# A change to a kernel

A Trainium2 kernel in raw Bass. Each change is traced through the code before it is run; then its result is given, and at the end why.

## The inputs

From the reference program:

~~~python
kernel_name = 'mk_gnn_ffn_d2_gnn_r8_b6f683'
~~~

The reference program's inputs, by name, type and shape:

~~~text
x: float32 [6250, 256]
src: int32 [106250]
dst: int32 [106250]
edge_attr_256: float32 [106250, 256]
edge_weight: float32 [106250]
node_vec1: float32 [6250, 1]
L0_gnn_W1: float32 [256, 128]
L0_gnn_b1: float32 [128]
L0_gnn_W2: float32 [128, 256]
L0_gnn_b2: float32 [256]
L0_ffn_router_w1: float32 [256, 128]
L0_ffn_router_b1: float32 [128]
L0_ffn_router_w2: float32 [128, 6]
L0_ffn_router_b2: float32 [6]
L0_ffn_expert_w1: float32 [6, 256, 256]
L0_ffn_expert_b1: float32 [6, 256]
L0_ffn_expert_w2: float32 [6, 256, 256]
L0_ffn_expert_b2: float32 [6, 256]
L0_ffn_expert_w3: float32 [6, 256, 256]
L0_ffn_expert_b3: float32 [6, 256]
L1_gnn_W_dense: float32 [256, 256]
L1_gnn_b_dense: float32 [256]
L1_gnn_W_edge: float32 [256, 256]
L1_gnn_b_edge: float32 [256]
L1_gnn_W_out: float32 [256, 256]
L1_gnn_b_out: float32 [256]
L1_ffn_gamma: float32 [256]
L1_ffn_beta: float32 [256]
L1_ffn_Wr: float32 [256, 8]
L1_ffn_br: float32 [8]
L1_ffn_W1: float32 [8, 256, 512]
L1_ffn_b1: float32 [8, 512]
L1_ffn_W2: float32 [8, 512, 256]
L1_ffn_b2: float32 [8, 256]
~~~

## The kernel

This version passes the check below. Parts that the changes do not touch are left out, as marked.

~~~python
import concourse.bass as bass
from concourse import mybir
from contextlib import ExitStack
import numpy as np
FP32 = mybir.dt.float32
BF16 = mybir.dt.bfloat16
I32 = mybir.dt.int32
U32 = mybir.dt.uint32
ALU = mybir.AluOpType
ACT = mybir.ActivationFunctionType
AX = mybir.AxisListType
P = 128
D = 256
KD = D // P
HID = 128
N = 6250
T = 52
NP = T * P
TG = 4
G = T // TG
GN = TG * P
# ... lines 22 to 41 left out
HALF = SLOT // 2
ROWS = (2 * N // SLOT + E1) * SLOT
FILLED = IT * SLOT
SG = 4
ZMAX = 20.0
LN2 = 0.6931471805599453
def take(eng, semaphore, n=1):
    eng.wait_ge(semaphore, n)
    eng.sem_inc(semaphore, -n)
# ... lines 51 to 64 left out
class Chip:
    def __init__(self, nc, ctx, io):
# ... lines 67 to 76 left out
        self.ident = sb("ident_sb", [P, P])
# ... lines 78 to 103 left out
def stage_setup(nc, c):
    io = c.io
    with ExitStack() as ctx:
        sb = lambda name, shape, dt=FP32: ctx.enter_context(nc.sbuf_tensor(name, shape, dt))
        sem = ctx.enter_context(Signals(nc))
# ... lines 109 to 125 left out
        def _(sp):
# ... lines 127 to 131 left out
            sp.dma_start(c.ident[:], io["ident"]).then_inc(x_in, 16)
# ... lines 133 to 177 left out
def stage_deviation(nc, c, name, moments=False):
    with ExitStack() as ctx:
        sb = lambda n, shape: ctx.enter_context(nc.sbuf_tensor(f"{name}_{n}", shape, FP32))
        sem = ctx.enter_context(Signals(nc, name + "_"))
# ... lines 182 to 186 left out
        def _(dve):
            if moments:
                with dve.Fori(0, G) as g:
# ... lines 190 to 193 left out
            link(dve, nc.vector.tensor_tensor(dev[:], c.rstd[:], c.rstd[:], ALU.mult), own)
            link(dve, nc.vector.scalar_tensor_tensor(dev[:], c.mv[:, :, 1], EPS, dev[:], ALU.add, ALU.mult), own)
            link(dve, nc.vector.tensor_scalar(dev[:], dev[:], -0.5, 1.5, ALU.mult, ALU.add), own)
            nc.vector.tensor_tensor(c.rstd[:], c.rstd[:], dev[:], ALU.mult)
        @block.scalar
        def _(act):
            act.wait_ge(mv_ready, 1)
            act.activation(dev[:], c.mv[:, :, 1], ACT.Sqrt, bias=c.eps[:]).then_inc(dev_done, 1)
def tokens(a, g, h):
    return a[..., bass.ds(g * GN + h * (GN // 2), GN // 2)]
def normalise(dve, nc, c, xn, g, h, xn_ready):
    for s in range(2):
        tile = bass.ds(g * TG + 2 * h + s, 1)
        last = nc.vector.tensor_scalar(xn[:, s, :], c.x[:, tile, :].rearrange("p a d -> p (a d)"),
                                       c.mv[:, tile, 0], c.rstd[:, tile], ALU.subtract, ALU.mult)
    last.then_inc(xn_ready, 1)
def transpose_half(nc, c, out, xn):
    for k in range(KD):
        for s in range(2):
            last = nc.tensor.transpose(out[:, k, s * P:(s + 1) * P], xn[:, s, k * P:(k + 1) * P], c.ident[:])
    return last
def store_rows(sp, table, g, h, rows, rows_ready, rows_out):
    take(sp, rows_ready[h])
    sp.dma_start(table[bass.ds(g * GN + h * (GN // 2), GN // 2), :].rearrange("(s p) d -> p s d", p=P),
                 rows[h][:]).then_inc(rows_out[h], 16)
def stage_support(nc, c):
    io = c.io
    with ExitStack() as ctx:
        sb = lambda name, shape, dt=FP32: ctx.enter_context(nc.sbuf_tensor(name, shape, dt))
        pb = lambda name, shape: ctx.enter_context(nc.psum_tensor(name, shape, FP32))
        sem = ctx.enter_context(Signals(nc))
        sem2 = lambda name: [sem(f"{name}{h}") for h in range(2)]
        w1 = sb("gw1", [P, KD, HID])
        xn = [sb(f"s_xn{h}", [P, 2, D]) for h in range(2)]
        xt = [sb(f"s_xt{h}", [P, KD, 2 * P]) for h in range(2)]
        rows = [sb(f"s_rows{h}", [P, 2, HID]) for h in range(2)]
        ps_t = [pb(f"s_pt{h}", [P, KD, 2 * P]) for h in range(2)]
        ps_y = [pb(f"s_py{h}", [P, 2, HID]) for h in range(2)]
        w_in = sem("s_w_in")
        xn_ready, pt_ready, xt_ready = sem2("s_xn_ready"), sem2("s_pt_ready"), sem2("s_xt_ready")
        py_ready, rows_ready = sem2("s_py_ready"), sem2("s_rows_ready")
        rows_out = sem2("s_rows_out")
        block = ctx.enter_context(nc.Block())
        @block.sync
        def _(sp):
            sp.dma_start(w1[:], io["g_w1"]).then_inc(w_in, 16)
            with sp.Fori(0, G) as g:
                for h in range(2):
                    store_rows(sp, c.t1, g, h, rows, rows_ready, rows_out)
# ... lines 243 to 245 left out
        def _(dve):
            dve.sem_inc(rows_out[0], 16)
            dve.sem_inc(rows_out[1], 16)
            with dve.Fori(0, G) as g:
                for h in range(2):
                    normalise(dve, nc, c, xn[h], g, h, xn_ready[h])
                for h in range(2):
                    take(dve, py_ready[h])
                    take(dve, rows_out[h], 16)
                    nc.vector.tensor_copy(rows[h][:], ps_y[h][:]).then_inc(rows_ready[h], 1)
        @block.scalar
        def _(act):
            with act.Fori(0, G) as g:
                for h in range(2):
                    take(act, pt_ready[h])
                    act.copy(xt[h][:], ps_t[h][:]).then_inc(xt_ready[h], 1)
        @block.tensor
        def _(pe):
            pe.wait_ge(w_in, 16)
            with pe.Fori(0, G) as g:
                for h in range(2):
                    take(pe, xn_ready[h])
                    transpose_half(nc, c, ps_t[h], xn[h]).then_inc(pt_ready[h], 1)
                for h in range(2):
                    take(pe, xt_ready[h])
                    for s in range(2):
                        for k in range(KD):
                            last = pe.matmul(ps_y[h][:, s, :], xt[h][:, k, s * P:(s + 1) * P], w1[:, k, :],
                                             start=k == 0, stop=k == KD - 1)
                    last.then_inc(py_ready[h], 1)
def stage_conv(nc, c, part, table):
    io, name = c.io, f"conv{part}"
    with ExitStack() as ctx:
        sb = lambda n, shape, dt=FP32: ctx.enter_context(nc.sbuf_tensor(f"{name}_{n}", shape, dt))
        pb = lambda n, shape: ctx.enter_context(nc.psum_tensor(f"{name}_{n}", shape, FP32))
        sem = ctx.enter_context(Signals(nc, name + "_"))
# ... lines 282 to 287 left out
        bias, parts, ones = bias_buffers(sb)
# ... lines 289 to 303 left out
        w_in, parts_ready = sem("w_in"), sem("parts_ready")
# ... lines 305 to 311 left out
        def _(sp):
# ... lines 313 to 319 left out
            sp.dma_start(we[:], io["l_we"]).then_inc(w_in, 16)
            sp.dma_start(bias[0][:], io["l_be"]).then_inc(w_in, 16)
# ... lines 322 to 348 left out
        def _(dve):
# ... lines 350 to 353 left out
            def mish_end(r):
                take(dve, q_ready[r])
                take(dve, neg_out[r], 16)
                link(dve, nc.vector.scalar_tensor_tensor(neg[r][:], q[r][:], -1.0, ps_z[r][:], ALU.add, ALU.mult), neg_own)
                dve.sem_inc(z_free[r], 1)
                dve.sem_inc(neg_ready[r], 1)
            def add(i, s):
# ... lines 361 to 363 left out
                link(dve, nc.vector.tensor_tensor(here, here, ps[s % 2][:], ALU.add), own)
# ... lines 365 to 368 left out
            def one_hots(i, half):
                part_of = lambda a: a[:, bass.ds(i * (SLOTS * CG) + half * HALF_COLS, HALF_COLS)].unsqueeze(2).to_broadcast([P, HALF_COLS, W])
                link(dve, nc.vector.tensor_tensor(hot[half][:], c.iota[:].unsqueeze(1).to_broadcast([P, HALF_COLS, W]), part_of(rel), ALU.is_equal), own)
                nc.vector.tensor_tensor(hot[half][:], hot[half][:], part_of(c.weight), ALU.mult).then_inc(hot_ready[half], 1)
            def step(i, first, final):
                for r in range(MISH):
                    for s in BEFORE[r]:
                        add(i, s)
                        if s % 3 == 2 and not final:
                            indices(i + 1, s // 3)
                    mish_begin(r)
                    if r and not final:
                        one_hots(i + 1, r - 1)
                    if r or not first:
                        mish_end((r - 1) % MISH)
# ... lines 384 to 395 left out
            dve.wait_ge(w_in, 32)
            split_bias(dve, nc, c, bias, parts, own)
            dve.sem_inc(parts_ready, 2)
            with dve.Fori(0, load_passes(dve)) as k:
# ... lines 400 to 402 left out
                step(0, True, False)
                with dve.Fori(1, IT - 1) as i:
                    step(i, False, False)
                step(IT - 1, False, True)
                mish_end(MISH - 1)
                nc.vector.tensor_scalar(rel[:], rel[:], -float(W), None, ALU.add)
                link(dve, nc.vector.tensor_scalar(window[:], window[:], float(W), float(NP), ALU.add, ALU.min), own)
# ... lines 410 to 453 left out
def stage_hidden(nc, c):
    io = c.io
    with ExitStack() as ctx:
        sb = lambda name, shape, dt=FP32: ctx.enter_context(nc.sbuf_tensor(name, shape, dt))
        sem = ctx.enter_context(Signals(nc))
        sem2 = lambda name: [sem(f"{name}{h}") for h in range(2)]
        b1 = sb("gb1", [P, 1])
        hid = [sb(f"h_hid{h}", [P, 2 * P]) for h in range(2)]
        rows = [sb(f"h_rows{h}", [P, 2, HID]) for h in range(2)]
        ps = [ctx.enter_context(nc.psum_tensor(f"h_ps{h}", [P, 2, HID], FP32)) for h in range(2)]
        b_in, own = sem("h_b_in"), sem("h_own")
        hid_ready, ps_ready, ps_free = sem2("h_hid_ready"), sem2("h_ps_ready"), sem2("h_ps_free")
        rows_ready, rows_out = sem2("h_rows_ready"), sem2("h_rows_out")
        block = ctx.enter_context(nc.Block())
        @block.sync
        def _(sp):
            sp.dma_start(b1[:], io["g_b1"]).then_inc(b_in, 16)
            with sp.Fori(0, G) as g:
                for h in range(2):
                    store_rows(sp, c.t2, g, h, rows, rows_ready, rows_out)
# ... lines 474 to 476 left out
        def _(act):
# ... lines 478 to 480 left out
            with act.Fori(0, G) as g:
                for h in range(2):
                    take(act, ps_free[h])
                    act.activation(hid[h][:], tokens(c.feat[:, 0, :], g, h), ACT.Relu, bias=b1[:]).then_inc(hid_ready[h], 1)
        @block.tensor
        def _(pe):
            with pe.Fori(0, G) as g:
                for h in range(2):
                    take(pe, hid_ready[h])
                    for s in range(2):
                        last = pe.transpose(ps[h][:, s, :], hid[h][:, s * P:(s + 1) * P], c.ident[:])
                    last.then_inc(ps_ready[h], 1)
        @block.vector
        def _(dve):
            dve.sem_inc(rows_out[0], 16)
            dve.sem_inc(rows_out[1], 16)
            with dve.Fori(0, G) as g:
                for h in range(2):
                    take(dve, ps_ready[h])
                    take(dve, rows_out[h], 16)
                    link(dve, nc.vector.tensor_copy(rows[h][:], ps[h][:]), own)
                    dve.sem_inc(rows_ready[h], 1)
                    dve.sem_inc(ps_free[h], 1)
def stage_convolved(nc, c):
    io = c.io
    with ExitStack() as ctx:
        sb = lambda name, shape, dt=FP32: ctx.enter_context(nc.sbuf_tensor(name, shape, dt))
        sem = ctx.enter_context(Signals(nc))
        sem2 = lambda name: [sem(f"{name}{h}") for h in range(2)]
# ... lines 510 to 512 left out
        w_in = sem("c_w_in")
        own = sem("c_own")
        moments = Moments(nc, c, lambda n, shape: sb("c_" + n, shape), sem)
        sums_ready, ps_ready, ps_free = sem2("c_sums_ready"), sem2("c_ps_ready"), sem2("c_ps_free")
        block = ctx.enter_context(nc.Block())
        @block.sync
        def _(sp):
            sp.dma_start(w2[:], io["g_w2"]).then_inc(w_in, 16)
            sp.dma_start(b2[:], io["g_b2"]).then_inc(w_in, 16)
        @block.scalar
        def _(act):
            act.sem_inc(ps_free[0], 1)
            act.sem_inc(ps_free[1], 1)
            with act.Fori(0, G) as g:
                for h in range(2):
                    take(act, ps_free[h])
                    act.copy(sums[h][:], tokens(c.feat[:, 0, :], g, h)).then_inc(sums_ready[h], 1)
        @block.tensor
        def _(pe):
            pe.wait_ge(w_in, 32)
            with pe.Fori(0, G) as g:
# ... lines 534 to 539 left out
        def _(dve):
            dve.wait_ge(w_in, 32)
            with dve.Fori(0, G) as g:
                for h in range(2):
                    x = c.x[:, bass.ds(g * TG + 2 * h, 2), :]
                    link(dve, nc.vector.tensor_tensor(x, x, b2[:].unsqueeze(1).to_broadcast([P, 2, D]), ALU.add), own)
                    take(dve, ps_ready[h])
                    link(dve, nc.vector.tensor_tensor(x, x, ps[h][:], ALU.add), own)
                    dve.sem_inc(ps_free[h], 1)
                moments.of(dve, g)
def stage_route(nc, c, mix):
    io, name = c.io, f"r{mix}"
    experts = (E0, E1)[mix]
    with ExitStack() as ctx:
        sb = lambda n, shape, dt=FP32: ctx.enter_context(nc.sbuf_tensor(f"{name}_{n}", shape, dt))
        pb = lambda n, shape: ctx.enter_context(nc.psum_tensor(f"{name}_{n}", shape, FP32))
        sem = ctx.enter_context(Signals(nc, name + "_"))
        sem2 = lambda n: [sem(f"{n}{h}") for h in range(2)]
        if mix == 0:
            w1, b1 = sb("w1", [P, KD, P]), sb("b1", [P, 1])
            hid = [sb(f"hid{h}", [P, 2 * P]) for h in range(2)]
            w2 = sb("w2", [P, E0])
        else:
            gamma, beta, w2 = sb("gamma", [P, KD]), sb("beta", [P, KD]), sb("w2", [P, KD, E1])
        xt = [sb(f"xt{h}", [P, KD, 2 * P]) for h in range(2)]
        b2 = sb("b2", [P, experts])
        iota8, real, before, ones = sb("iota8", [P, 8]), sb("real", [P, NT]), sb("before", [P, P]), sb("ones", [P, P])
        xn = [sb(f"xn{h}", [P, 2, D]) for h in range(2)]
# ... lines 568 to 572 left out
        at = sb("at", [P, NT, 2])
        gap, share = sb("gap", [P, NT]), sb("share", [P, NT])
        is_nth = [sb(f"is_nth{n}", [P, NT, 8]) for n in range(2)]
        chosen = sb("chosen", [P, NT, 8])
        upto = [sb(f"upto{n}", [P, NT, 8]) for n in range(2)]
        place, picked, row = sb("place", [P, NT, 8]), sb("picked", [P, NT, 8]), sb("row", [P, NT])
        filled, filled_i, slots_i = sb("filled", [P, 8]), sb("filled_i", [P, 8], I32), sb("slots_i", [P, 8], I32)
        slots_f, start_f = sb("slots_f", [P, 8]), sb("start_f", [P, 8])
        slots_upto = [sb(f"slots_upto{n}", [P, 8]) for n in range(2)]
        ps_rank, ps_all = pb("rank", [P, 64, 8]), pb("all", [P, 64, 8])
        ps_t = [pb(f"pt{h}", [P, KD, 2 * P]) for h in range(2)]
        ps_h = [pb(f"ph{h}", [P, 2 * P]) for h in range(2)]
# ... lines 585 to 590 stand in the diff
        block = ctx.enter_context(nc.Block())
        loads = ([(w1, "r0_w1"), (b1, "r0_b1"), (w2, "r0_w2"), (b2, "r0_b2")] if mix == 0 else
                 [(gamma, "r1_gamma"), (beta, "r1_beta"), (w2, "r1_w2"), (b2, "r1_b2")])
        loads += [(iota8, "iota8"), (real, "real"), (before, "before")]
        @block.sync
        def _(sp):
            for tile, key in loads:
                sp.dma_start(tile[:], io[key]).then_inc(w_in, 16)
        @block.vector
        def _(dve):
            def running_sum(bufs, size, cut):
                now, step = 0, 1
                while step < size:
                    a, b = bufs[now], bufs[1 - now]
                    nc.vector.tensor_copy(cut(b, 0, step), cut(a, 0, step))
                    link(dve, nc.vector.tensor_tensor(cut(b, step, size), cut(a, step, size), cut(a, 0, size - step), ALU.add), own)
                    now, step = 1 - now, 2 * step
                return bufs[now]
# ... lines 609 to 621 stand in the diff
                link(dve, nc.vector.tensor_reduce(top[:], some, AX.X, ALU.max), own)
                nc.vector.tensor_tensor(some, some, wide(top[:]), ALU.subtract).then_inc(shifted_ready, 1)
                take(dve, exp_ready)
                link(dve, nc.vector.tensor_reduce(total[:], some, AX.X, ALU.add), own)
                link(dve, nc.vector.reciprocal(total[:], total[:]), own)
                link(dve, nc.vector.tensor_tensor(some, some, wide(total[:]), ALU.mult), own)
            for t in range(NT):
                last = nc.vector.max(best[:, t, :], logit[:, t, :])
            link(dve, last, own)
            nc.vector.tensor_tensor(gap[:], best[:, :, 1], best[:, :, 0], ALU.subtract).then_inc(gap_ready, 1)
            for t in range(NT):
# ... lines 633 to 639 left out
            link(dve, nc.vector.tensor_tensor(chosen[:], is_nth[0][:], is_nth[1][:], ALU.add), own)
            nc.vector.tensor_tensor(chosen[:], chosen[:], over(real[:]), ALU.mult).then_inc(chosen_ready, 1)
# ... lines 642 to 645 left out
            nc.vector.tensor_tensor(c.gate[:, :, 1], gap[:], share[:], ALU.mult)
# ... lines 647 to 649 left out
            link(dve, nc.vector.tensor_scalar(filled[:], upto_t[:, NT - 1, :], 1.0, float(SLOT - 1), ALU.max, ALU.add), own)
# ... lines 651 to 654 left out
            link(dve, nc.vector.tensor_copy(slots_upto[0][:], slots_i[:]), own)
            slots_e = running_sum(slots_upto, 8, lambda a, i, j: a[:, i:j])
            link(dve, nc.vector.tensor_tensor(start_f[:], slots_e[:], slots_f[:], ALU.subtract), own)
            link(dve, nc.vector.tensor_scalar(start_f[:], start_f[:], float(SLOT), None, ALU.mult), own)
            nc.vector.tensor_copy(c.start[:], start_f[0:1, :])
            link(dve, nc.vector.tensor_tensor(place[:], upto_t[:], ps_all[:, 0:NT, :], ALU.subtract), own)
            link(dve, nc.vector.tensor_tensor(place[:], place[:], ps_rank[:, 0:NT, :], ALU.add), own)
            link(dve, nc.vector.tensor_tensor(place[:], place[:], start_f[:].unsqueeze(1).to_broadcast([P, NT, 8]), ALU.add), own)
            for n in range(2):
                link(dve, nc.vector.tensor_tensor(picked[:], is_nth[n][:], place[:], ALU.mult), own)
                link(dve, nc.vector.tensor_reduce(row[:], picked[:], AX.X, ALU.add), own)
# ... lines 666 to 675 stand in the diff
                        for k in range(KD):
# ... lines 677 to 717 stand in the diff
            pe.matmul(ps_all[:, 0:NT, :].rearrange("p t e -> p (t e)"), ones[:], flat, start=True, stop=True).then_inc(rank_ready, 1)
def stage_scatter(nc, c, mix):
    name = f"sc{mix}"
    steps = WHOLE // (2 * SG)
    with ExitStack() as ctx:
        sb = lambda n, shape, dt=FP32: ctx.enter_context(nc.sbuf_tensor(f"{name}_{n}", shape, dt))
        sem = ctx.enter_context(Signals(nc, name + "_"))
        xn = [sb(f"xn{r}", [P, SG, D]) for r in range(2)]
        idx = [sb(f"idx{r}", [P, SG, 2], I32) for r in range(2)]
        xn_ready, idx_ready = [sem(f"xn_ready{r}") for r in range(2)], sem("idx_ready")
        scattered = [nc.alloc_semaphore(f"{name}_scattered{r}") for r in range(2)]
# ... lines 729 to 732 left out
        def _(dve):
            def rows(i, r):
                for s in range(SG):
                    tile = bass.ds(i * (2 * SG) + r * SG + s, 1)
                    last = nc.vector.tensor_scalar(xn[r][:, s, :], c.x[:, tile, :].rearrange("p a d -> p (a d)"),
                                                   c.mv[:, tile, 0], c.rstd[:, tile], ALU.subtract, ALU.mult)
                last.then_inc(xn_ready[r], 1)
            for r in range(2):
                rows(0, r)
            with dve.Fori(1, steps) as i:
                for r in range(2):
                    dve.wait_ge(scattered[r], i * per_step)
                    rows(i, r)
            dve.wait_ge(scattered[0], steps * per_step)
            nc.vector.tensor_scalar(xn[0][:, 0, :], c.x[:, WHOLE, :], c.mv[:, WHOLE, 0:1], c.rstd[:, WHOLE:WHOLE + 1],
                                    ALU.subtract, ALU.mult).then_inc(xn_ready[0], 1)
# ... lines 749 to 751 left out
        def _(pool):
            def scatter(r, s, rows):
                for n in range(2):
                    pool.indirect_dma_start(
                        c.rows_d[:, :], bass.IndirectOffsetOnAxis(ap=idx[r][0:rows, s, n:n + 1], axis=0),
                        xn[r][0:rows, s, :], None,
                    ).then_inc(scattered[r], 16)
            with pool.Fori(0, steps) as i:
                for r in range(2):
                    take(pool, xn_ready[r])
# ... lines 762 to 765 left out
            take(pool, xn_ready[0])
# ... lines 767 to 769 left out
def stage_combine(nc, c, mix):
    name = f"cb{mix}"
    steps = WHOLE // (2 * SG)
    with ExitStack() as ctx:
        sb = lambda n, shape, dt=FP32: ctx.enter_context(nc.sbuf_tensor(f"{name}_{n}", shape, dt))
        sem = ctx.enter_context(Signals(nc, name + "_"))
        outs = [sb(f"outs{r}", [P, SG, 2, D]) for r in range(2)]
        idx = [sb(f"idx{r}", [P, SG, 2], I32) for r in range(2)]
        moments = Moments(nc, c, sb, sem) if mix == 0 else None
# ... lines 779 to 784 left out
        def _(pool):
            def gather(r, s, rows):
                for n in range(2):
                    pool.indirect_dma_start(
                        outs[r][0:rows, s, n, :], None, c.outs_d[:, :],
                        bass.IndirectOffsetOnAxis(ap=idx[r][0:rows, s, n:n + 1], axis=0),
# ... lines 791 to 805 left out
        def _(dve):
            with dve.Fori(0, steps) as i:
                for r in range(2):
                    dve.wait_ge(gathered[r], i * per_step + per_step)
                    for n in range(2):
                        for s in range(SG):
                            tile = bass.ds(i * (2 * SG) + r * SG + s, 1)
                            x = c.x[:, tile, :].rearrange("p a d -> p (a d)")
                            last = nc.vector.scalar_tensor_tensor(x, outs[r][:, s, n, :], c.gate[:, tile, n], x, ALU.mult, ALU.add)
                        link(dve, last, own)
                    dve.sem_inc(outs_free[r], 1)
                    if mix == 0:
# ... lines 818 to 820 left out
            for n in range(2):
                link(dve, nc.vector.scalar_tensor_tensor(x, outs[0][0:last_rows, 0, n, :], c.gate[0:last_rows, WHOLE, n:n + 1], x,
                                                         ALU.mult, ALU.add), own)
            if mix == 0:
                moments.of(dve, G - 1)
def stage_experts(nc, c, mix):
    io, name = c.io, f"e{mix}"
    experts = (E0, E1)[mix]
    hm = (KD, HM)[mix]
    with ExitStack() as ctx:
        sb = lambda n, shape, dt=FP32: ctx.enter_context(nc.sbuf_tensor(f"{name}_{n}", shape, dt))
        pb = lambda n, shape: ctx.enter_context(nc.psum_tensor(f"{name}_{n}", shape, FP32))
        sem = ctx.enter_context(Signals(nc, name + "_"))
        sem2 = lambda n: [sem(f"{n}{h}") for h in range(2)]
# ... lines 835 to 837 left out
        if mix == 0:
            w_mid, b_mid = [sb(f"w_mid{e}", [P, KD, D]) for e in range(E0)], sb("b_mid", [P, E0, KD])
            mid = [sb(f"mid{h}", [P, KD, HALF]) for h in range(2)]
            ps_m = [pb(f"pm{h}", [P, KD, HALF]) for h in range(2)]
        else:
            gamma, beta = sb("gamma", [P, KD]), sb("beta", [P, KD])
        rows = [sb(f"rows{h}", [P, 2, D]) for h in range(2)]
        xt = [sb(f"xt{h}", [P, KD, HALF]) for h in range(2)]
        hid = [sb(f"hid{h}", [P, hm, HALF]) for h in range(2)]
        outs = [sb(f"outs{h}", [P, 2, D]) for h in range(2)]
        ps_t = [pb(f"pt{h}", [P, KD, HALF]) for h in range(2)]
        ps_h = [pb(f"ph{h}", [P, hm, HALF]) for h in range(2)]
# ... lines 850 to 856 stand in the diff
        small = [(b_first, f"m{mix}_b1"), (b_last, f"m{mix}_blast")]
        small += [(b_mid, "m0_b2")] if mix == 0 else [(gamma, "r1_gamma"), (beta, "r1_beta")]
        layers = [(w_first, "m0_w1"), (w_mid, "m0_w2"), (w_last, "m0_w3")] if mix == 0 else [(w_first, "m1_w1"), (w_last, "m1_w2")]
        def slots(eng, e):
            return eng.value_load(c.slots[0:1, e:e + 1], min_val=1, max_val=-(-N // SLOT))
        def half_rows(table, start, j, h):
            at = nc.s_assert_within(start + j * SLOT, 0, ROWS - SLOT, skip_runtime_bounds_check_because="the slots of all experts fit in ROWS")
            return table[bass.ds(at + h * HALF, HALF), :].rearrange("(s p) d -> p s d", p=P)
        @block.gpsimd
        def _(pool):
            for e in range(experts):
                for w, key in layers:
                    pool.dma_start(w[e][:], io[key][e]).then_inc(w_in[e], 16)
        @block.sync
        def _(sp):
            for tile, key in small:
                sp.dma_start(tile[:], io[key]).then_inc(b_in, 16)
            for h in range(2):
                sp.sem_inc(rows_free[h], 1)
            for e in range(experts):
                start = sp.value_load(c.start[0:1, e:e + 1], min_val=0, max_val=ROWS - SLOT)
                with sp.Fori(0, slots(sp, e)) as j:
                    for h in range(2):
                        take(sp, rows_free[h])
                        sp.dma_start(rows[h][:], half_rows(c.rows_d, start, j, h)).then_inc(rows_in[h], 16)
        @block.tensor
        def _(pe):
            def layer(out, w, given, blocks):
                for m in range(blocks):
                    for k in range(KD):
                        last = pe.matmul(out[:, m, :], w[:, k, m * P:(m + 1) * P], given[:, k, :], start=k == 0, stop=k == KD - 1)
                return last
            for e in range(experts):
                pe.wait_ge(w_in[e], 16 * len(layers))
# ... lines 891 to 899 stand in the diff
                            take(pe, hid_ready[h])
                            layer(ps_m[h], w_mid[e], hid[h], KD).then_inc(pm_ready[h], 1)
                    given, ready = (mid, mid_ready) if mix == 0 else (hid, hid_ready)
                    for h in range(2):
                        take(pe, ready[h])
                        for s in range(2):
                            for k in range(hm):
                                last = pe.matmul(ps_y[h][:, s, :], given[h][:, k, s * P:(s + 1) * P], w_last[e][:, k, :],
                                                 start=k == 0, stop=k == hm - 1)
                        last.then_inc(py_ready[h], 1)
        @block.scalar
        def _(act):
            act.wait_ge(b_in, 16 * len(small))
            for e in range(experts):
# ... lines 914 to 919 stand in the diff
                        last.then_inc(hid_ready[h], 1)
                    for h in range(2):
                        take(act, outs_ready[h])
                        act.dma_start(half_rows(c.outs_d, start, j, h), outs[h][:]).then_inc(outs_out[h], 16)
            for h in range(2):
                act.wait_ge(outs_out[h], 16)
        @block.vector
        def _(dve):
            for h in range(2):
                dve.sem_inc(outs_out[h], 16)
            dve.wait_ge(b_in, 16 * len(small))
# ... lines 931 to 944 stand in the diff
                            take(dve, pm_ready[h])
                            for m in range(KD):
                                last = nc.vector.tensor_scalar(mid[h][:, m, :], ps_m[h][:, m, :], b_mid[:, e, m:m + 1], 0.0,
                                                               ALU.add, ALU.max)
                            last.then_inc(mid_ready[h], 1)
                    for h in range(2):
                        take(dve, py_ready[h])
                        take(dve, outs_out[h], 16)
                        nc.vector.tensor_tensor(outs[h][:], ps_y[h][:], b_last[:, e, :].unsqueeze(1).to_broadcast([P, 2, D]),
                                                ALU.add).then_inc(outs_ready[h], 1)
def split_bias(dve, nc, c, bias, parts, own):
    b, high, rest, total = bias
    link(dve, nc.vector.tensor_copy(high[:], b[:]), own)
    link(dve, nc.vector.tensor_scalar(total[:], high[:], c.ident[0:3, 0:1], None, ALU.mult), own)
    link(dve, nc.vector.tensor_tensor(rest[:], b[:], high[:], ALU.subtract), own)
    for row in (1, 2):
        link(dve, nc.vector.tensor_copy(high[:], rest[:]), own)
        link(dve, nc.vector.scalar_tensor_tensor(total[:], high[:], c.ident[0:3, row:row + 1], total[:], ALU.mult, ALU.add), own)
        link(dve, nc.vector.tensor_tensor(rest[:], rest[:], high[:], ALU.subtract), own)
    link(dve, nc.vector.tensor_copy(parts[:], total[:]), own)
def bias_buffers(sb):
    return ((sb("bias", [3, D]), sb("bias_high", [3, D], BF16), sb("bias_rest", [3, D]), sb("bias_total", [3, D])),
            sb("bias_parts", [3, D], BF16), sb("ones3", [3, P], BF16))
def mish_factor(act, q, ln2, own, ready):
    link(act, act.activation(q, q, ACT.Exp), own)
    link(act, act.activation(q, q, ACT.Square, bias=1.0), own)
    link(act, act.activation(q, q, ACT.Ln, bias=1.0), own)
    act.activation(q, q, ACT.Exp, scale=-1.0, bias=ln2[:]).then_inc(ready, 1)
def log_exp_table(act):
    act.preload_act_table_set("natural_log_exp_and_others")
def stage_node_mish(nc, c):
    io = c.io
    with ExitStack() as ctx:
        sb = lambda n, shape, dt=FP32: ctx.enter_context(nc.sbuf_tensor(f"n_{n}", shape, dt))
        pb = lambda n, shape: ctx.enter_context(nc.psum_tensor(f"n_{n}", shape, FP32))
        sem = ctx.enter_context(Signals(nc, "n_"))
        sem2 = lambda n: [sem(f"{n}{h}") for h in range(2)]
        wd = sb("wd", [P, KD, D])
        bias, parts, ones = bias_buffers(sb)
        ln2 = sb("ln2", [P, 1])
        xn = [sb(f"xn{h}", [P, 2, D]) for h in range(2)]
        xt = [sb(f"xt{h}", [P, KD, 2 * P]) for h in range(2)]
        q = [sb(f"q{h}", [P, 2, D]) for h in range(2)]
        rows = [sb(f"rows{h}", [P, 2, D]) for h in range(2)]
        ps_t = [pb(f"pt{h}", [P, KD, 2 * P]) for h in range(2)]
        ps_y = [pb(f"py{h}", [P, 2, D]) for h in range(2)]
        ps_u = [pb(f"pu{h}", [P, KD, 2 * P]) for h in range(2)]
        w_in, own, act_own, parts_ready = sem("w_in"), sem("own"), sem("act_own"), sem("parts_ready")
        xn_ready, pt_ready, xt_ready, py_ready = sem2("xn_ready"), sem2("pt_ready"), sem2("xt_ready"), sem2("py_ready")
        z_ready, q_ready, rows_ready, rows_pe = sem2("z_ready"), sem2("q_ready"), sem2("rows_ready"), sem2("rows_pe")
        pu_ready, rows_out, py_free = sem2("pu_ready"), sem2("rows_out"), sem2("py_free")
        block = ctx.enter_context(nc.Block())
        @block.sync
        def _(sp):
            sp.dma_start(wd[:], io["l_wd"]).then_inc(w_in, 16)
            sp.dma_start(bias[0][:], io["l_bd"]).then_inc(w_in, 16)
            with sp.Fori(0, G) as g:
                for h in range(2):
                    store_rows(sp, c.t3, g, h, rows, rows_ready, rows_out)
# ... lines 1004 to 1006 left out
        def _(dve):
            def finish(h):
                take(dve, q_ready[h])
                link(dve, nc.vector.tensor_scalar(q[h][:], q[h][:], -1.0, 1.0, ALU.mult, ALU.add), own)
                take(dve, rows_out[h], 16)
                link(dve, nc.vector.tensor_tensor(rows[h][:], q[h][:], ps_y[h][:], ALU.mult), own)
# ... lines 1013 to 1018 left out
            def step(g, h, first, final):
                take(dve, py_ready[h])
                nc.vector.tensor_scalar(q[h][:], ps_y[h][:], ZMAX, None, ALU.min).then_inc(z_ready[h], 1)
                if not final:
                    normalise(dve, nc, c, xn[h], g + 1, h, xn_ready[h])
                if h or not first:
                    finish(1 - h)
                if not first:
                    keep(g - 1, h)
# ... lines 1028 to 1032 left out
            dve.wait_ge(w_in, 32)
            split_bias(dve, nc, c, bias, parts, own)
            dve.sem_inc(parts_ready, 2)
            for h in range(2):
                normalise(dve, nc, c, xn[h], 0, h, xn_ready[h])
            for h in range(2):
                step(0, h, True, False)
            with dve.Fori(1, G - 1) as g:
                for h in range(2):
                    step(g, h, False, False)
            for h in range(2):
                step(G - 1, h, False, True)
            finish(1)
            keep(G - 1, 0)
            keep(G - 1, 1)
        @block.scalar
        def _(act):
            def evacuate(h):
                take(act, pt_ready[h])
                act.copy(xt[h][:], ps_t[h][:]).then_inc(xt_ready[h], 1)
            def step(h, final):
                if not (final and h):
                    evacuate(1 - h)
                take(act, z_ready[h])
                mish_factor(act, q[h][:], ln2, act_own, q_ready[h])
            act.wait_ge(parts_ready, 1)
            log_exp_table(act)
            evacuate(0)
            with act.Fori(0, G - 1) as g:
                for h in range(2):
                    step(h, False)
            for h in range(2):
                step(h, True)
        @block.tensor
        def _(pe):
            def turn(h):
                take(pe, xn_ready[h])
                transpose_half(nc, c, ps_t[h], xn[h]).then_inc(pt_ready[h], 1)
            def turn_back(h):
                take(pe, rows_pe[h])
                transpose_half(nc, c, ps_u[h], rows[h]).then_inc(pu_ready[h], 1)
            def step(h, first, final):
                if not (final and h):
                    turn(1 - h)
                take(pe, xt_ready[h])
                take(pe, py_free[h])
                for s in range(2):
                    for k in range(KD):
                        pe.matmul(ps_y[h][:, s, :], xt[h][:, k, s * P:(s + 1) * P], wd[:, k, :], start=k == 0, stop=False)
                    last = pe.matmul(ps_y[h][:, s, :], ones[:], parts[:], start=False, stop=True)
                last.then_inc(py_ready[h], 1)
                if not first:
                    turn_back(h)
            pe.wait_ge(parts_ready, 1)
            turn(0)
            for h in range(2):
                step(h, True, False)
            with pe.Fori(1, G - 1) as g:
                for h in range(2):
                    step(h, False, False)
            for h in range(2):
                step(h, False, True)
            turn_back(0)
            turn_back(1)
def stage_edges(nc, c):
    RING = 3
    with ExitStack() as ctx:
        sb = lambda n, shape, dt=FP32: ctx.enter_context(nc.sbuf_tensor(f"x_{n}", shape, dt))
        pb = lambda n, shape: ctx.enter_context(nc.psum_tensor(f"x_{n}", shape, FP32))
        sem = ctx.enter_context(Signals(nc, "x_"))
# ... lines 1103 to 1154 left out
        def _(act):
            with act.Fori(0, load_passes(act)) as k:
                with act.Fori(0, IT) as i:
                    for s in range(SLOTS):
                        take(act, own)
                        act.activation(node[s][:], node[s][:], ACT.Relu).then_inc(msg_ready, 1)
        @block.vector
        def _(dve):
# ... lines 1163 to 1169 left out
            def add(i, s):
# ... lines 1171 to 1174 left out
                link(dve, nc.vector.tensor_tensor(here, here, ps_a[s % RING][:], ALU.add), add_own)
# ... lines 1176 to 1178 left out
            def step(k, i, final):
                for s in range(SLOTS):
                    message(k, i, s)
                    add(i if s else i - 1, (s - 1) % SLOTS)
                    if s == 0:
                        indices(i, 1)
                    if s == 3 and not final:
                        indices(i + 1, 0)
            nc.vector.tensor_copy(rel[:], c.dstrel[:])
            link(dve, nc.vector.tensor_copy(window[:], c.base[:]), add_own)
            with dve.Fori(0, load_passes(dve)) as k:
                indices(0, 0)
                indices(0, 1)
                for s in range(SLOTS):
                    message(k, 0, s)
                    if s:
                        add(0, s - 1)
                    if s == 3:
                        indices(1, 0)
                with dve.Fori(1, IT - 1) as i:
                    step(k, i, False)
                step(k, IT - 1, True)
                add(IT - 1, SLOTS - 1)
                nc.vector.tensor_scalar(rel[:], rel[:], -float(W), None, ALU.add)
                link(dve, nc.vector.tensor_scalar(window[:], window[:], float(W), float(NP), ALU.add, ALU.min), add_own)
def stage_node_out(nc, c):
    io = c.io
    with ExitStack() as ctx:
        sb = lambda n, shape, dt=FP32: ctx.enter_context(nc.sbuf_tensor(f"o_{n}", shape, dt))
        sem = ctx.enter_context(Signals(nc, "o_"))
        sem2 = lambda name: [sem(f"{name}{n}") for n in range(2)]
        wo = sb("wo", [P, KD, D])
        bias, parts, ones = bias_buffers(sb)
        ln2 = sb("ln2", [P, 1])
        xt = [sb(f"xt{n}", [P, KD, GN]) for n in range(2)]
        q = [sb(f"q{n}", [P, TG, D]) for n in range(2)]
        ps_y = [ctx.enter_context(nc.psum_tensor(f"o_py{n}", [P, TG, D], FP32)) for n in range(2)]
        w_in, own, act_own, parts_ready = sem("w_in"), sem("own"), sem("act_own"), sem("parts_ready")
        moments = Moments(nc, c, sb, sem)
        py_free = sem2("py_free")
        xt_ready, xt_free, py_ready, z_ready, q_ready = sem2("xt_ready"), sem2("xt_free"), sem2("py_ready"), sem2("z_ready"), sem2("q_ready")
        block = ctx.enter_context(nc.Block())
        @block.sync
        def _(sp):
            sp.dma_start(wo[:], io["l_wo"]).then_inc(w_in, 16)
            sp.dma_start(bias[0][:], io["l_bo"]).then_inc(w_in, 16)
        @block.gpsimd
        def _(pool):
            def copy(g, n):
                take(pool, xt_free[n])
                nc.gpsimd.tensor_copy(xt[n][:], c.feat[:, :, bass.ds(g * GN, GN)]).then_inc(xt_ready[n], 1)
            for n in range(2):
                pool.sem_inc(xt_free[n], 1)
            with pool.Fori(0, G // 2) as i:
                for n in range(2):
                    copy(i * 2 + n, n)
            copy(G - 1, 0)
        @block.tensor
        def _(pe):
            def product(n):
                take(pe, xt_ready[n])
                take(pe, py_free[n])
                for s in range(TG):
                    for k in range(KD):
                        pe.matmul(ps_y[n][:, s, :], xt[n][:, k, s * P:(s + 1) * P], wo[:, k, :], start=k == 0, stop=False)
# ... lines 1244 to 1246 left out
            with pe.Fori(0, G // 2) as i:
# ... lines 1248 to 1251 left out
        def _(act):
# ... lines 1253 to 1257 left out
            with act.Fori(0, G // 2) as i:
# ... lines 1259 to 1262 left out
        def _(dve):
            def begin(n):
                take(dve, py_ready[n])
                dve.sem_inc(xt_free[n], 1)
                nc.vector.tensor_scalar(q[n][:], ps_y[n][:], ZMAX, None, ALU.min).then_inc(z_ready[n], 1)
            def finish(g, n):
                x = c.x[:, bass.ds(g * TG, TG), :]
                take(dve, q_ready[n])
                link(dve, nc.vector.scalar_tensor_tensor(q[n][:], q[n][:], -1.0, ps_y[n][:], ALU.add, ALU.mult), own)
# ... lines 1272 to 1278 left out
            dve.wait_ge(w_in, 32)
            split_bias(dve, nc, c, bias, parts, own)
# ... lines 1281 to 1284 left out
            with dve.Fori(1, G // 2) as i:
# ... lines 1286 to 1290 left out
            finish(G - 2, 1)
            finish(G - 1, 0)
# ... lines 1293 to 1324 left out
def kernel(**inp):
# ... lines 1326 to 1336 left out
    arrays = {
# ... lines 1338 to 1343 left out
        "ident": np.eye(P, dtype=np.float32),
# ... lines 1345 to 1383 left out
~~~

## The check

Each version is built for the chip and then run in the instruction-level simulator with its race detector on. The run must end, and the outputs must be finite and agree with the reference within bounds. A version can fail by a data race, a semaphore race, a deadlock, NaN or inf, wrong values, a read of memory that it has not written, or a refusal by the build. The simulator fills memory that was never written with NaN and refuses most reads of bytes that still belong to an earlier tile.

## Change 1, to the kernel above

~~~diff
--- before.py
+++ after.py
@@ -585,6 +585,7 @@
         ps_l = [pb(f"pl{h}", [P, 2, 8]) for h in range(2)]
         w_in, own = sem("w_in"), sem("own")
         xn_ready, pt_ready, xt_ready = sem2("xn_ready"), sem2("pt_ready"), sem2("xt_ready")
+        xn_free, xt_free, pl_free = sem2("xn_free"), sem2("xt_free"), sem2("pl_free")
         ph_ready, hid_ready, pl_ready = sem2("ph_ready"), sem2("hid_ready"), sem2("pl_ready")
         shifted_ready, exp_ready, gap_ready, gap_exp = sem("shifted_ready"), sem("exp_ready"), sem("gap_ready"), sem("gap_exp")
         chosen_ready, rank_ready = sem("chosen_ready"), sem("rank_ready")
@@ -609,13 +610,23 @@
             nc.vector.memset(logit[:], -1e30)
             nc.vector.memset(ones[:], 1.0)
             dve.wait_ge(w_in, 16 * len(loads))
-            with dve.Fori(0, G) as g:
-                for h in range(2):
-                    normalise(dve, nc, c, xn[h], g, h, xn_ready[h])
+            def logits(g):
                 for h in range(2):
                     take(dve, pl_ready[h])
+                    if mix == 1:
+                        dve.sem_inc(xt_free[h], 1)
                     link(dve, nc.vector.tensor_tensor(logit[:, bass.ds(g * TG + 2 * h, 2), 0:experts], ps_l[h][:, :, 0:experts],
                                                       b2[:].unsqueeze(1).to_broadcast([P, 2, experts]), ALU.add), own)
+                    dve.sem_inc(pl_free[h], 1)
+            for h in range(2):
+                dve.sem_inc(pl_free[h], 1)
+                normalise(dve, nc, c, xn[h], 0, h, xn_ready[h])
+            with dve.Fori(0, G - 1) as g:
+                for h in range(2):
+                    take(dve, xn_free[h])
+                    normalise(dve, nc, c, xn[h], g + 1, h, xn_ready[h])
+                logits(g)
+            logits(G - 1)
             if mix == 0:
                 some = logit[:, :, 0:experts]
                 wide = lambda ap: ap.unsqueeze(2).to_broadcast([P, T, experts])
@@ -666,10 +677,12 @@
                 nc.vector.tensor_copy(c.row[:, :, n], row[:])
         @block.scalar
         def _(act):
-            act.wait_ge(w_in, 16 * len(loads))
-            with act.Fori(0, G) as g:
+            def evacuate():
                 for h in range(2):
                     take(act, pt_ready[h])
+                    act.sem_inc(xn_free[h], 1)
+                    if mix == 1:
+                        take(act, xt_free[h])
                     if mix == 0:
                         last = act.copy(xt[h][:], ps_t[h][:])
                     else:
@@ -677,41 +690,57 @@
                             last = act.activation(xt[h][:, k, :], ps_t[h][:, k, :], ACT.Identity,
                                                   scale=gamma[:, k:k + 1], bias=beta[:, k:k + 1])
                     last.then_inc(xt_ready[h], 1)
+            def hidden():
+                for h in range(2):
+                    take(act, ph_ready[h])
+                    act.activation(hid[h][:], ps_h[h][:], ACT.Relu, bias=b1[:]).then_inc(hid_ready[h], 1)
+            act.wait_ge(w_in, 16 * len(loads))
+            if mix == 1:
+                for h in range(2):
+                    act.sem_inc(xt_free[h], 1)
+            evacuate()
+            with act.Fori(0, G - 1) as g:
                 if mix == 0:
-                    for h in range(2):
-                        take(act, ph_ready[h])
-                        act.activation(hid[h][:], ps_h[h][:], ACT.Relu, bias=b1[:]).then_inc(hid_ready[h], 1)
+                    hidden()
+                evacuate()
             if mix == 0:
+                hidden()
                 take(act, shifted_ready)
                 act.activation(logit[:, :, 0:experts], logit[:, :, 0:experts], ACT.Exp).then_inc(exp_ready, 1)
             take(act, gap_ready)
             act.activation(gap[:], gap[:], ACT.Exp).then_inc(gap_exp, 1)
         @block.tensor
         def _(pe):
-            pe.wait_ge(w_in, 16 * len(loads))
-            with pe.Fori(0, G) as g:
+            def turn():
                 for h in range(2):
                     take(pe, xn_ready[h])
                     transpose_half(nc, c, ps_t[h], xn[h]).then_inc(pt_ready[h], 1)
-                if mix == 0:
-                    for h in range(2):
-                        take(pe, xt_ready[h])
+            def step(final):
+                for h in range(2):
+                    take(pe, xt_ready[h])
+                    if mix == 0:
                         for k in range(KD):
                             last = pe.matmul(ps_h[h][:], w1[:, k, :], xt[h][:, k, :], start=k == 0, stop=k == KD - 1)
                         last.then_inc(ph_ready[h], 1)
-                    for h in range(2):
+                if not final:
+                    turn()
+                for h in range(2):
+                    if mix == 0:
                         take(pe, hid_ready[h])
-                        for s in range(2):
+                    take(pe, pl_free[h])
+                    for s in range(2):
+                        if mix == 0:
                             last = pe.matmul(ps_l[h][:, s, 0:E0], hid[h][:, s * P:(s + 1) * P], w2[:], start=True, stop=True)
-                        last.then_inc(pl_ready[h], 1)
-                else:
-                    for h in range(2):
-                        take(pe, xt_ready[h])
-                        for s in range(2):
+                        else:
                             for k in range(KD):
                                 last = pe.matmul(ps_l[h][:, s, 0:E1], xt[h][:, k, s * P:(s + 1) * P], w2[:, k, :],
                                                  start=k == 0, stop=k == KD - 1)
-                        last.then_inc(pl_ready[h], 1)
+                    last.then_inc(pl_ready[h], 1)
+            pe.wait_ge(w_in, 16 * len(loads))
+            turn()
+            with pe.Fori(0, G - 1) as g:
+                step(False)
+            step(True)
             take(pe, chosen_ready)
             flat = chosen[:].rearrange("p t e -> p (t e)")
             pe.matmul(ps_rank[:, 0:NT, :].rearrange("p t e -> p (t e)"), before[:], flat, start=True, stop=True)
@@ -850,7 +879,8 @@
         ps_y = [pb(f"py{h}", [P, 2, D]) for h in range(2)]
         b_in = sem("b_in")
         w_in = [sem(f"w_in{e}") for e in range(experts)]
-        rows_in, rows_free, pt_ready, xt_ready = sem2("rows_in"), sem2("rows_free"), sem2("pt_ready"), sem2("xt_ready")
+        rows_in, rows_free, xt_ready = sem2("rows_in"), sem2("rows_free"), sem2("xt_ready")
+        pt_ready = [[sem(f"pt_ready{h}_{k}") for k in range(KD)] for h in range(2)]
         ph_ready, hid_ready, pm_ready, mid_ready = sem2("ph_ready"), sem2("hid_ready"), sem2("pm_ready"), sem2("mid_ready")
         py_ready, outs_ready, outs_out = sem2("py_ready"), sem2("outs_ready"), sem2("outs_out")
         block = ctx.enter_context(nc.Block())
@@ -891,9 +921,12 @@
                 with pe.Fori(0, slots(pe, e)) as j:
                     for h in range(2):
                         take(pe, rows_in[h], 16)
-                        transpose_half(nc, c, ps_t[h], rows[h]).then_inc(pt_ready[h], 1)
+                        for k in range(KD):
+                            for s in range(2):
+                                last = pe.transpose(ps_t[h][:, k, s * P:(s + 1) * P], rows[h][:, s, k * P:(k + 1) * P], c.ident[:])
+                            last.then_inc(pt_ready[h][k], 1)
                     for h in range(2):
-                        take(pe, xt_ready[h])
+                        take(pe, xt_ready[h], KD)
                         layer(ps_h[h], w_first[e], xt[h], hm).then_inc(ph_ready[h], 1)
                     if mix == 0:
                         for h in range(2):
@@ -914,6 +947,14 @@
                 start = act.value_load(c.start[0:1, e:e + 1], min_val=0, max_val=ROWS - SLOT)
                 with act.Fori(0, slots(act, e)) as j:
                     for h in range(2):
+                        take(act, pt_ready[h][1])
+                        act.sem_inc(rows_free[h], 1)
+                        if mix == 0:
+                            last = act.copy(xt[h][:, 1, :], ps_t[h][:, 1, :])
+                        else:
+                            last = act.activation(xt[h][:, 1, :], ps_t[h][:, 1, :], ACT.Identity, scale=gamma[:, 1:2], bias=beta[:, 1:2])
+                        last.then_inc(xt_ready[h], 1)
+                    for h in range(2):
                         take(act, ph_ready[h])
                         for m in range(hm):
                             last = act.activation(hid[h][:, m, :], ps_h[h][:, m, :], (ACT.Relu, ACT.Gelu)[mix], bias=b_first[:, e, m:m + 1])
@@ -931,14 +972,12 @@
             for e in range(experts):
                 with dve.Fori(0, slots(dve, e)) as j:
                     for h in range(2):
-                        take(dve, pt_ready[h])
-                        dve.sem_inc(rows_free[h], 1)
+                        take(dve, pt_ready[h][0])
                         if mix == 0:
-                            last = nc.vector.tensor_copy(xt[h][:], ps_t[h][:])
+                            last = nc.vector.tensor_copy(xt[h][:, 0, :], ps_t[h][:, 0, :])
                         else:
-                            for k in range(KD):
-                                last = nc.vector.tensor_scalar(xt[h][:, k, :], ps_t[h][:, k, :], gamma[:, k:k + 1], beta[:, k:k + 1],
-                                                               ALU.mult, ALU.add)
+                            last = nc.vector.tensor_scalar(xt[h][:, 0, :], ps_t[h][:, 0, :], gamma[:, 0:1], beta[:, 0:1],
+                                                           ALU.mult, ALU.add)
                         last.then_inc(xt_ready[h], 1)
                     if mix == 0:
                         for h in range(2):
~~~

### Trace

1. Hunks in order.
- Route: six new semaphores, `xn_free`, `xt_free` and `pl_free`, two halves each.
- Route vector: first `normalise` peeled, loop of G-1 = 12 trips, `logits(g)` after `normalise(g + 1)`, tail `logits(G - 1)`.
- Route scalar: `evacuate` and `hidden`, first evacuation peeled.
- Route tensor: `turn` and `step(final)`, with the next group's transposes between the two matmul groups.
- Experts: `pt_ready` becomes four semaphores, indexed [h][k].
- Experts tensor: one increment per k; `take(pe, xt_ready[h], KD)`.
- Experts scalar: evacuates k=1 and now frees `rows[h]`.
- Experts vector: evacuates only k=0.

2. Route trip counts, with T=52, TG=4, G=13. Vector normalises group 0 and then 1 to 12: 13. Scalar evacuates 1 + 12, and `hidden()` runs 12 + 1. Tensor turns 1 + 12, and steps 12 + 1. `logits` runs 12 + 1. All match. Vector takes `xn_free[h]` 12 times against 13 increments, and `pl_free` starts at 1 and gets 13 against 13 takes; each ends with a surplus of one and starves nothing.

3. Can `xn[h]` be overwritten while it is being transposed? Scalar does `take(act, pt_ready[h])` and then `act.sem_inc(xn_free[h], 1)`. `pt_ready` rides on the last transpose, and the Trainium skill's tensor page says matmuls start and complete in program order. Vector takes `xn_free[h]` before writing group g+1. Ordered.

4. Can `ps_t[h]` in route be rewritten early? In `step`, both `take(pe, xt_ready[h])` precede `turn()`, and each `xt_ready` rides on the scalar evacuation of that half. Group 1's transposes therefore follow both reads of group 0.

5. `xt[h]` in route. For mix 0 the `ps_h` matmuls precede `turn()`, so `pt_ready` of g+1 implies that their reads of `xt` ended. For mix 1 the matmuls come after `turn()`, so that argument is lost; the guard is `take(act, xt_free[h])`, which vector increments after `take(dve, pl_ready[h])`. Trip 0: scalar sets 1 and takes it in the first `evacuate()`; the next unit needs `pl_ready` of group 0. A second credit cannot arrive before the first is used, since group 0's `pl_ready` depends on that evacuation.

6. Does the mix 1 ring stall? Scalar in `evacuate` of group 1 waits for `xt_free[0]`, which needs `pl_ready[0]` of group 0. Tensor reaches that matmul after `turn()` of group 1, which needs `xn_ready` of group 1, hence `xn_free` from evacuation 0. That was already given, and `logits(0)` follows. The cycle is open. For mix 0, scalar runs hidden(0), evacuate(1); tensor runs ph(0), turn(1), pl(0). `hid_ready` comes from hidden(0), which waits only for ph(0). On the last trip evacuate(12) precedes hidden(12), as `step(True)` requires.

7. `hid`, `ps_h`, `ps_l`. `hid[h]` of g+1 is written after `ph_ready` of g+1, behind the pl matmuls of g in tensor order. `ps_h` of g+1 follows both `hid_ready` takes of g. `ps_l[h]` is held by `pl_free`, incremented after the `link`ed read; the body of `link` is left out. The operands in these moves are unchanged tiles.

8. Experts, credits. Does `take(pe, xt_ready[h], KD)` mix trips? KD=2; vector and scalar each give one. Vector's second increment needs `pt_ready[h][0]` of trip j+1, transposed only after tensor consumed both units of trip j. The count never holds two from one engine. `rows_free` now comes after `pt_ready[h][1]`, which follows all four transposes, so the DMA into `rows[h]` is safe. Scalar's order evacuate, hid, outs DMA matches tensor's order; `rows_free` for j+1 is issued at the head of trip j, so no ring closes.

9. Experts, bytes. Vector writes `xt[h][:, 0, :]`, scalar writes `xt[h][:, 1, :]`; together they cover what `layer` reads. For mix 1, scalar reads `gamma[:, 1:2]` and `beta[:, 1:2]`, loaded under `small` and awaited by `act.wait_ge(b_in, 16 * len(small))`. Scalar may read PSUM and write SBUF, so the operands are legal. Values agree with the old per-k scaling. `xt[h]` of j+1 is written only after transposes issued behind the reads of j.

10. Experts, PSUM banks. `half_rows` splits HALF rows as `(s p)` with p=128 into `rows[h]` of [P, 2, D], so HALF = 256. `ps_t[h]` is [P, 2, 256] FP32: 2 × 256 × 4 = 2048 bytes, the size of one bank. The mix 0 tiles pt, ph, pm, py are eight such tensors, one bank each; k=0 and k=1 share a bank.

Old code: one `pt_ready[h]` after four transposes, then one engine read. New code: after two transposes `last.then_inc(pt_ready[h][k], 1)` releases vector with k=0, and tensor goes straight on to the k=1 transposes into columns 256 to 511 of the same bank. Does any line hold tensor until vector's read ends? The next tensor waits are `rows_in[1]` and `xt_ready`, both after the k=1 transposes. None.

11. Follow trip 0, h=0. Vector, parked at `take(dve, pt_ready[0][0])`, starts `tensor_copy(xt[0][:, 0, :], ps_t[0][:, 0, :])` on all 128 partitions. Tensor writes `ps_t[0][:, 1, 0:128]` and then 128:256 over the same partitions. Bytes are disjoint, but the skill's PSUM page says two engines on one bank and quadrant collide whatever the address, raise `PSUM_COLLISION`, and return wrong data to the reader. Next, scalar's read of k=1 after `pt_ready[0][1]` is also unordered with vector's read of k=0; the page counts read against read too. The same holds for h=1 and every slot in both mixes.

12. Does byte disjointness excuse it? By bytes there is no overlap, and a detector that looked only at bytes would accept it. Its granularity is not in the printed code. The hardware rule is per bank × quadrant, and the check includes a race detector.

13. Weighing. The route pipeline closes on `xn_free`, `xt_free` and `pl_free`. The experts' values and credits close too. The remaining fault is the split of one `ps_t[h]` bank between tensor writes, vector reads and scalar reads with no order, present from the first expert slot of mix 0. The forecast is a race report of the bank-conflict kind; the doubt is whether the detector works by bank or by byte.

Verdict before the run: it fails with a data race (chance of passing: 42 in 100).

### Result

The version failed with a data race.

~~~text
PsumBankConflict: PSUM bank conflict (core 0): DVE READ(e0_pt0) and the earlier PE WRITE(e0_pt0) both use PSUM bank 2, partitions 0-31, and nothing orders them: the earlier instruction is PE instruction #4726 and engine DVE is only synchronized with PE instructions through #4724.
Prior Instruction I-4052 :  PE Matmult out=[dt.float32@e0_pt0_set+384:[[512, 128], [1, 128]]] in=[dt.float32@ident_sb_set:[[128, 128], [1, 128]], dt.float32@e0_rows0_set+384:[[512, 128], [1, 128]]] start_tensor_calc=True stop_tensor_calc=True is_transpose=True tile_size=(128, 128) tile_position=(0, 0)  update:S[e0_pt_ready0_1]++1
Current Instruction I-4814 : DVE TensorCopy out=[dt.float32@e0_xt0_set:[[512, 128], [1, 256]]] in=[dt.float32@e0_pt0_set:[[512, 128], [1, 256]]]  update:S[e0_xt_ready0]++1
~~~

## Trying a fix

Steps 10 and 11 found this: vector's k=0 read of `e0_pt0` is synchronised through PE #4724, while #4726 writes k=1 in bank 2. The repair must order all four transposes, vector's read and scalar's read per half, in both mixes; mix 0 has no spare bank.

~~~diff
--- before.py
+++ after.py
@@ -925,7 +925,7 @@
                             for s in range(2):
                                 last = pe.transpose(ps_t[h][:, k, s * P:(s + 1) * P], rows[h][:, s, k * P:(k + 1) * P], c.ident[:])
-                            last.then_inc(pt_ready[h][k], 1)
+                        last.then_inc(pt_ready[h][0], 1)
                     for h in range(2):
-                        take(pe, xt_ready[h], KD)
+                        take(pe, xt_ready[h])
                         layer(ps_h[h], w_first[e], xt[h], hm).then_inc(ph_ready[h], 1)
                     if mix == 0:
@@ -979,5 +979,5 @@
                             last = nc.vector.tensor_scalar(xt[h][:, 0, :], ps_t[h][:, 0, :], gamma[:, 0:1], beta[:, 0:1],
                                                            ALU.mult, ALU.add)
-                        last.then_inc(xt_ready[h], 1)
+                        last.then_inc(pt_ready[h][1], 1)
                     if mix == 0:
                         for h in range(2):
~~~

Tensor's fourth transpose releases vector, vector's finished evacuation releases scalar, and scalar's single `xt_ready` unit releases tensor, so no two engines hold one `ps_t` bank unordered. Both engines still share the evacuation, and scalar can read half 0 while vector reads half 1. Each semaphore gains and loses one unit per trip, and vector's evacuation never waits for scalar's. The remaining risk is a hidden fault in the mix 1 route, which the first failure may have preceded. Chance of passing: 88 in 100.

The patched version passed the check.

The run confirms the order and the counts, not on a chip. The patch cures the fault. It gives up the overlap within a half, and `rows_free` now also waits for vector's evacuation. Two phrases of the forecast are too wide: "never waits for scalar's" holds within a trip, since the next waits through `take(pe, xt_ready[h])`; "Each semaphore" fits `pt_ready` and `xt_ready`, but `rows_in` gains 16.

## Why change 1 failed

The rule is that of the Trainium skill's PSUM page: engines are kept apart by bank × quadrant, not by address, and read against read counts too. Before the change one `pt_ready[h]` followed all four transposes, vector alone read `ps_t[h]`, and `take(pe, xt_ready[h])` held back the next trip's writes.

A chip would be harmed if the accesses overlap in time: `PSUM_COLLISION`, and mostly wrong data for the reader. Not run on a chip.

The trace in hindsight. The forecast was right. Step 10 decided it, by the bank size and the absence of any tensor wait between the k=0 signal and the k=1 transposes; step 11 followed the pair that was reported. The doubt of step 12, whether the detector goes by bytes or by bank, is settled for a tensor write against a vector read: it reports the bank although the columns are disjoint. The vector and scalar read pair of step 11 was not reported in the failing run; the patched version orders it through `pt_ready[h][1]`, so no run shows whether the detector reports two reads. Step 7 rested on the left-out body of `link`; the route pipeline it covers stands in the patched version, which passed.

To carry over. When a completion signal for one PSUM tile is split so that a reader starts on part of it, work out the tile's bytes per partition: if the parts share a bank and quadrant, the reader must be ordered against the remaining tensor writes and any other engine's read, though the columns are disjoint.
